# A change to a kernel

A Trainium2 kernel in raw Bass. Each change is traced through the code before it is run; then its result is given, and at the end why.

## The inputs

The reference program's inputs, by name, type and shape:

~~~text
r_dense_features: float32 [2048, 128]
ids: int32 [2048, 26]
tbl_0: float32 [12500, 128]
tbl_1: float32 [125000, 128]
tbl_2: float32 [1000, 128]
tbl_3: float32 [12500, 128]
tbl_4: float32 [1000, 128]
tbl_5: float32 [12500, 128]
tbl_6: float32 [1000, 128]
tbl_7: float32 [1000, 128]
tbl_8: float32 [1000, 128]
tbl_9: float32 [1250, 128]
tbl_10: float32 [1000, 128]
tbl_11: float32 [1250, 128]
tbl_12: float32 [12500, 128]
tbl_13: float32 [1250, 128]
tbl_14: float32 [1000, 128]
tbl_15: float32 [12500, 128]
tbl_16: float32 [1000, 128]
tbl_17: float32 [1250, 128]
tbl_18: float32 [1000, 128]
tbl_19: float32 [12500, 128]
tbl_20: float32 [12500, 128]
tbl_21: float32 [1000, 128]
tbl_22: float32 [12500, 128]
tbl_23: float32 [12500, 128]
tbl_24: float32 [1000, 128]
tbl_25: float32 [1000, 128]
W_top1: float32 [607, 512]
b_top1: float32 [512]
W_top2: float32 [512, 256]
b_top2: float32 [256]
W_top3: float32 [256, 1]
~~~

## The kernel

This version passes the check below. Lines that stand in the diff are not repeated here, as marked.

~~~python
from contextlib import ExitStack
import numpy as np
import concourse.bass as bass
from concourse import mybir
ALU = mybir.AluOpType
ACT = mybir.ActivationFunctionType
# ... lines 7 to 61 stand in the diff
        r1 = sb("r1", [P, M1, TILE], F32)
# ... lines 63 to 85 stand in the diff
        pairs_hi_out = sem("pairs_hi_out")
        pairs_split = sem("pairs_split")
        layer = [sem(f"layer{b}") for b in range(2)]
# ... lines 89 to 324 stand in the diff
~~~

## The check

Each version is built for the chip and then run in the instruction-level simulator with its race detector on. The run must end, and the outputs must be finite and agree with the reference within bounds. A version can fail by a data race, a semaphore race, a deadlock, NaN or inf, wrong values, a read of memory that it has not written, or a refusal by the build. The simulator fills memory that was never written with NaN and refuses most reads of bytes that still belong to an earlier tile. The race detector takes semaphore waits and drains, with what follows from them, as order. Queue order serves between TensorE's matmuls and transposes, except in the row-tile case below; on another engine it does not order a compute instruction's write after an earlier compute instruction's read, whatever the distance. It also counts as data races, when nothing orders them, two engines on one PSUM bank and 32-partition quadrant, reads included; two matmuls from different row tiles of one tiling mode into one bank and quadrant; and two Pool instructions in which different Q7 cores both read or both write the same 16 partitions, the cores being counted from each operand's start partition. A wait on an engine's compute instruction covers its earlier compute instructions. Most reads of SBUF or PSUM bytes last written under another tensor's name are refused, padding included.

## Change 1, to the kernel above

~~~diff
--- before.py
+++ after.py
@@ -7,55 +7,72 @@
 F32 = mybir.dt.float32
 F32R = mybir.dt.float32r
 I32 = mybir.dt.int32
-U32 = mybir.dt.uint32
 P = 128
 FEATURES = 26
 VECTORS = FEATURES + 1
 SLOT = 32
-MOVED = 28
 QUAD = P // SLOT
 GROUPS = 4
-JJ = MOVED // GROUPS
+JJ = -(-VECTORS // GROUPS)
 SUBS = 2
 TILE = SUBS * P
-BLOCKS = (VECTORS + 3) // 4
 BATCHES = 4
 BQ = P // QUAD // BATCHES
 UPPER1, UPPER2 = 512, 256
 M1, M2 = UPPER1 // P, UPPER2 // P
-def block_vectors(b):
-    return range(4 * b, min(4 * b + 4, VECTORS))
-def uses(bank, steps):
-    return (steps - bank + 1) // 2
-def build_dlrm_tower(nc, ids, dense, tables, w1_pairs, w1_dense, b1, w2, b2, w3, eye, out):
+LOOKED_UP = [2, 4, 6, 7, 8, 10]
+GATHERED = [f for f in range(FEATURES) if f not in LOOKED_UP]
+ORDER = LOOKED_UP + GATHERED + [FEATURES]
+NL, NG = len(LOOKED_UP), len(GATHERED)
+CHUNKS = 8
+HALVES = 2
+HC = CHUNKS // HALVES
+LB = NL // 2
+GB = -(-(NG + 1) // 4)
+BLOCKS = LB + SUBS * GB
+ACT_SAMPLES, DVE_SAMPLES = (0, 1, 2), (3,)
+FREE = 1
+BANKS = 2
+def bank_of(block):
+    return block % 2
+def blocks_in(bank, blocks=BLOCKS):
+    return (blocks - bank + 1) // 2
+def gathered_vectors(g):
+    return range(4 * g, min(4 * g + 4, NG + 1))
+STEPS = M1 + M2 + 1
+def build_dlrm_tower(nc, ids, looked_ids, dense, tables, small_tables, w1_pairs, w1_dense, b1, w2, b2, w3, eye,
+                     row_numbers, out):
     tiles = dense.shape[0] // TILE
     ctx = ExitStack()
     with ctx:
         def sb(name, shape, dt):
             return ctx.enter_context(nc.sbuf_tensor(name, shape, dt))
+        def psum(name, shape):
+            return ctx.enter_context(nc.psum_tensor(name, shape, F32))
         def sem(name):
             return ctx.enter_context(nc.semaphore(name))
         w1_raw = sb("w1_raw", [P, JJ, UPPER1], F32)
-        wd_raw = sb("wd_raw", [P, 2, UPPER1], F32)
-        wd_sum = sb("wd_sum", [P, UPPER1], F32)
-        w2_raw = sb("w2_raw", [P, M1, UPPER2], F32)
         w1_hi = sb("w1_hi", [P, JJ, UPPER1], F32R)
         w1_lo = sb("w1_lo", [P, JJ, UPPER1], F32R)
-        wd_hi2 = sb("wd_hi2", [P, UPPER1], F32R)
-        wd_lo2 = sb("wd_lo2", [P, UPPER1], F32R)
+        wd_sum = sb("wd_sum", [P, UPPER1], F32)
         wd_hi = sb("wd_hi", [P, UPPER1], F32R)
+        wd_lo = sb("wd_lo", [P, UPPER1], F32R)
         w2_hi = sb("w2_hi", [P, M1, UPPER2], F32R)
         w2_lo = sb("w2_lo", [P, M1, UPPER2], F32R)
         w3_sb = sb("w3_sb", [P, M2], F32)
         b1_sb = sb("b1_sb", [P, M1], F32)
         b2_sb = sb("b2_sb", [P, M2], F32)
         eye_sb = sb("eye_sb", [P, P], F32)
+        rown_sb = sb("rown_sb", [P, CHUNKS], F32)
+        table_hi = sb("table_hi", [P, NL, CHUNKS, P], F32R)
+        table_lo = sb("table_lo", [P, NL, CHUNKS, P], F32R)
         idx = [sb(f"idx{u}", [P, FEATURES], I32) for u in range(SUBS)]
-        rows = [sb(f"rows{u}", [P, VECTORS, P], F32) for u in range(SUBS)]
-        half = sb("half", [P, P, SLOT], F32R)
-        rest = sb("rest", [P, P, SLOT], F32R)
-        x_half = sb("x_half", [P, TILE], F32R)
-        x_rest = sb("x_rest", [P, TILE], F32R)
+        spread = sb("spread", [P, NL, TILE], I32)
+        onehot = sb("onehot", [P, CHUNKS, TILE], F32R)
+        rows = [sb(f"rows{u}", [P, NG + 1, P], F32) for u in range(SUBS)]
+        vectors = sb("vectors", [P, TILE, SLOT], F32)
+        x_hi = sb("x_hi", [P, TILE], F32R)
+        x_lo = sb("x_lo", [P, TILE], F32R)
         pairs = sb("pairs", [P, JJ, P], F32)
         pairs_hi = sb("pairs_hi", [P, JJ, TILE], F32R)
         pairs_lo = sb("pairs_lo", [P, JJ, TILE], F32R)
@@ -63,23 +80,36 @@
         r1_hi = sb("r1_hi", [P, M1, TILE], F32R)
         r1_lo = sb("r1_lo", [P, M1, TILE], F32R)
         r2 = sb("r2", [P, M2, TILE], F32)
-        y = sb("y", [1, tiles * TILE], F32)
-        ps_t = [ctx.enter_context(nc.psum_tensor(f"ps_t{b}", [P, 4, P], F32)) for b in range(2)]
-        ps_g = [ctx.enter_context(nc.psum_tensor(f"ps_g{b}", [P, BQ, P], F32)) for b in range(2)]
-        ps_h = [ctx.enter_context(nc.psum_tensor(f"ps_h{b}", [P, 512], F32)) for b in range(2)]
-        weights_in = sem("weights_in")
-        eye_in = sem("eye_in")
+        y = sb("y", [1, TILE], F32)
+        stage = vectors[:].rearrange("p s v -> p (s v)")
+        table_raw = stage[:, 0:NL * CHUNKS * P].rearrange("p (f c d) -> p f c d", f=NL, c=CHUNKS)
+        at = NL * CHUNKS * P
+        wd_raw = stage[:, at:at + 2 * UPPER1].rearrange("p (c n) -> p c n", c=2)
+        w2_raw = stage[:, at + 2 * UPPER1:at + 2 * UPPER1 + M1 * UPPER2].rearrange("p (k n) -> p k n", k=M1)
+        ps_v = [psum(f"ps_v{b}", [P, 512]) for b in range(2)]
+        ps_g = [psum(f"ps_g{b}", [P, BQ, P]) for b in range(2)]
+        ps_h = [psum(f"ps_h{b}", [P, 512]) for b in range(2)]
+        constants_in = sem("constants_in")
+        tables_in = sem("tables_in")
+        small_weights_in = sem("small_weights_in")
+        w1_in = sem("w1_in")
+        rounded = sem("rounded")
+        summed = sem("summed")
+        tables_split = sem("tables_split")
         weights_split = sem("weights_split")
-        rounded = sem("rounded")
+        stage_read = sem("stage_read")
         pads_zeroed = sem("pads_zeroed")
         idx_in = [sem(f"idx_in{u}") for u in range(SUBS)]
         dense_in = [sem(f"dense_in{u}") for u in range(SUBS)]
-        gathering = sem("gathering")
         rows_in = [sem(f"rows_in{u}") for u in range(SUBS)]
         rows_used = [sem(f"rows_used{u}") for u in range(SUBS)]
+        gathering = sem("gathering")
+        spread_in = sem("spread_in")
+        onehot_made = sem("onehot_made")
+        onehot_used = sem("onehot_used")
         turned = [sem(f"turned{b}") for b in range(2)]
-        half_out = [sem(f"half_out{b}") for b in range(2)]
-        rest_out = [sem(f"rest_out{b}") for b in range(2)]
+        vectors_out = [sem(f"vectors_out{b}") for b in range(2)]
+        x_hi_out = sem("x_hi_out")
         products = [sem(f"products{b}") for b in range(2)]
         act_moved = sem("act_moved")
         dve_moved = sem("dve_moved")
@@ -89,236 +119,374 @@
         layer_read = [sem(f"layer_read{b}") for b in range(2)]
         r1_split = sem("r1_split")
         stored = sem("stored")
-        STEPS = M1 + M2 + 1
+        y_sent = sem("y_sent")
         block = ctx.enter_context(nc.Block())
         @block.sync
         def _(sp):
-            sp.dma_start(eye_sb[:], eye).then_inc(eye_in, 16)
-            with sp.Fori(0, tiles) as t:
+            def load_spread(t):
+                sp.dma_start(spread[:], looked_ids[:, bass.ds(t * TILE, TILE)].partition_broadcast(P)
+                             ).then_inc(spread_in, 16)
+            def load_idx(t, u):
+                sp.dma_start(idx[u][:], ids[bass.ds(t * TILE + u * P, P), :]).then_inc(idx_in[u], 16)
+            def load_dense(t, u):
+                sp.dma_start(rows[u][:, NG, :], dense[bass.ds(t * TILE + u * P, P), :]
+                             ).then_inc(dense_in[u], 16)
+            def store(t):
+                bank = (STEPS - 1) % 2
+                sp.wait_ge(layer_read[bank], t * blocks_in(bank, STEPS) + (blocks_in(bank, STEPS) + FREE))
+                sp.dma_start(out[bass.ds(t * TILE, TILE), :].rearrange("b o -> o b"), y[:]).then_inc(stored, 16)
+                sp.wait_ge(stored, t * 16 + 16)
+                sp.sem_inc(y_sent, 1)
+            for u in range(SUBS):
+                load_idx(0, u)
+            load_spread(0)
+            sp.dma_start(rown_sb[:], row_numbers).then_inc(constants_in, 16)
+            sp.dma_start(eye_sb[:], eye).then_inc(constants_in, 16)
+            for u in range(SUBS):
+                load_dense(0, u)
+            with sp.Fori(0, tiles - 1) as t:
+                sp.wait_ge(onehot_made, t * (NL * HALVES) + NL * HALVES)
+                load_spread(t + 1)
                 for u in range(SUBS):
-                    sp.wait_ge(rows_in[u], t * (16 * FEATURES))
-                    sp.dma_start(idx[u][:], ids[bass.ds(t * TILE + u * P, P), :]).then_inc(idx_in[u], 16)
-                for u in range(SUBS):
-                    sp.wait_ge(rows_used[u], t)
-                    sp.dma_start(rows[u][:, FEATURES, :],
-                                 dense[bass.ds(t * TILE + u * P, P), :]).then_inc(dense_in[u], 16)
-            sp.wait_ge(layer_read[(STEPS - 1) % 2], tiles * uses((STEPS - 1) % 2, STEPS))
-            sp.dma_start(out.rearrange("b o -> o b"), y[:]).then_inc(stored, 16)
-            sp.wait_ge(stored, 16)
+                    sp.wait_ge(rows_in[u], t * (16 * NG) + 16 * NG)
+                    load_idx(t + 1, u)
+                    sp.wait_ge(rows_used[u], t + (1 + FREE))
+                    load_dense(t + 1, u)
+                store(t)
+            store(tiles - 1)
         @block.gpsimd
         def _(pool):
             with pool.Fori(0, tiles) as t:
                 for u in range(SUBS):
                     pool.wait_ge(idx_in[u], t * 16 + 16)
-                    pool.wait_ge(rows_used[u], t)
+                    pool.wait_ge(rows_used[u], t + FREE)
                     pool.sem_inc(gathering, 1)
-                    for f in range(FEATURES):
+                    for n, f in enumerate(GATHERED):
                         nc.gpsimd.indirect_dma_start(
-                            rows[u][:, f, :], None, tables[f],
+                            rows[u][:, n, :], None, tables[f],
                             bass.IndirectOffsetOnAxis(ap=idx[u][:, f:f + 1], axis=0),
                         ).then_inc(rows_in[u], 16)
         @block.tensor
         def _(pe):
-            pe.wait_ge(eye_in, 16)
-            pe.wait_ge(weights_split, 1)
-            pe.wait_ge(pads_zeroed, 2)
-            with pe.Fori(0, tiles) as t:
-                for u in range(SUBS):
-                    pe.wait_ge(rows_in[u], t * (16 * FEATURES) + 16 * FEATURES)
-                    pe.wait_ge(dense_in[u], t * 16 + 16)
-                    for b in range(BLOCKS):
-                        bank = b % 2
-                        per = uses(bank, BLOCKS)
-                        pe.wait_ge(rest_out[bank], t * (SUBS * per) + (u * per + b // 2))
-                        for n, v in enumerate(block_vectors(b)):
-                            last = nc.tensor.transpose(ps_t[bank][:, n, :], rows[u][:, v, :], eye_sb[:])
-                        last.then_inc(turned[bank], 1)
-                    for bank in range(2):
-                        per = uses(bank, BLOCKS)
-                        pe.wait_ge(rest_out[bank], t * (SUBS * per) + (u + 1) * per)
-                    for k in range(BATCHES):
-                        if k < 2:
-                            pe.wait_ge(act_moved, t * (SUBS * BATCHES) + u * BATCHES)
-                            pe.wait_ge(dve_moved, t * (SUBS * BATCHES) + u * BATCHES)
-                        else:
-                            pe.wait_ge(act_moved, t * (SUBS * BATCHES) + u * BATCHES + k - 1)
-                            pe.wait_ge(dve_moved, t * (SUBS * BATCHES) + u * BATCHES + k - 1)
-                        for q in range(BQ):
-                            s = (k * BQ + q) * QUAD
-                            moving = half[:, s:s + QUAD, 0:MOVED]
-                            to = ps_g[k % 2][:, q, 0:QUAD * MOVED]
-                            nc.tensor.matmul(to, half[:, s:s + QUAD, :].rearrange("p s f -> p (s f)"),
-                                             moving, start=True, stop=False)
-                            last = nc.tensor.matmul(to, rest[:, s:s + QUAD, :].rearrange("p s f -> p (s f)"),
-                                                    moving, start=False, stop=True)
-                        last.then_inc(products[k % 2], 1)
-                def product(step, terms, m=P):
-                    bank = step % 2
-                    pe.wait_ge(layer_read[bank], t * uses(bank, STEPS) + step // 2)
-                    for n, (stationary, moving) in enumerate(terms):
-                        last = nc.tensor.matmul(ps_h[bank][0:m, 0:TILE], stationary, moving,
-                                                start=n == 0, stop=n == len(terms) - 1)
-                    last.then_inc(layer[bank], 1)
-                pe.wait_ge(pairs_split, t * SUBS + SUBS)
+            def bank_free(t, b):
+                bank = bank_of(b)
+                pe.wait_ge(vectors_out[bank], t * blocks_in(bank) + (blocks_in(bank, b) + FREE))
+            def look_up(t, l):
+                b = l // 2
+                if l % 2 == 0:
+                    bank_free(t, b)
+                to = ps_v[bank_of(b)][:, (l % 2) * TILE:(l % 2 + 1) * TILE]
+                for c in range(CHUNKS):
+                    if c % HC == 0:
+                        pe.wait_ge(onehot_made, t * (NL * HALVES) + (l * HALVES + c // HC + 1))
+                    nc.tensor.matmul(to, table_hi[:, l, c, :], onehot[:, c, :], start=c == 0, stop=False)
+                    last = nc.tensor.matmul(to, table_lo[:, l, c, :], onehot[:, c, :],
+                                            start=False, stop=c == CHUNKS - 1)
+                    if c % HC == HC - 1:
+                        last.then_inc(turned[bank_of(b)] if l % 2 and c == CHUNKS - 1 else onehot_used, 1)
+            def turn(t, u):
+                pe.wait_ge(rows_in[u], t * (16 * NG) + 16 * NG)
+                pe.wait_ge(dense_in[u], t * 16 + 16)
+                for g in range(GB):
+                    b = LB + u * GB + g
+                    bank_free(t, b)
+                    for n, v in enumerate(gathered_vectors(g)):
+                        last = nc.tensor.transpose(ps_v[bank_of(b)][:, n * P:(n + 1) * P],
+                                                   rows[u][:, v, :], eye_sb[:])
+                    last.then_inc(turned[bank_of(b)], 1)
+            def multiply_pairs(t, u):
+                for bank in range(2):
+                    pe.wait_ge(vectors_out[bank],
+                               t * blocks_in(bank) + (blocks_in(bank, LB + (u + 1) * GB) + FREE))
+                for k in range(BATCHES):
+                    before = t * (SUBS * BATCHES) + (u * BATCHES + k - 1 + BANKS)
+                    pe.wait_ge(act_moved, before)
+                    pe.wait_ge(dve_moved, before)
+                    for q in range(BQ):
+                        s = u * P + (k * BQ + q) * QUAD
+                        last = nc.tensor.matmul(
+                            ps_g[k % 2][:, q, 0:QUAD * VECTORS],
+                            vectors[:, s:s + QUAD, :].rearrange("p s v -> p (s v)"),
+                            vectors[:, s:s + QUAD, 0:VECTORS], start=True, stop=True)
+                    last.then_inc(products[k % 2], 1)
+            def tower_step(t, step, terms, m=P):
+                bank = step % 2
+                pe.wait_ge(layer_read[bank], t * blocks_in(bank, STEPS) + (step // 2 + FREE))
+                for n, (stationary, moving) in enumerate(terms):
+                    last = nc.tensor.matmul(ps_h[bank][0:m, 0:TILE], stationary, moving,
+                                            start=n == 0, stop=n == len(terms) - 1)
+                last.then_inc(layer[bank], 1)
+            def three(w_hi, w_lo, a_hi, a_lo):
+                return [(w_hi, a_hi), (w_lo, a_hi), (w_hi, a_lo)]
+            def layer1(t):
+                pe.wait_ge(pairs_split, t * SUBS + (SUBS + FREE))
                 for m in range(M1):
                     c = slice(m * P, m * P + P)
-                    terms = [(wd_hi2[:, c], x_half[:]), (wd_lo2[:, c], x_half[:]), (wd_hi[:, c], x_rest[:])]
+                    terms = three(wd_hi[:, c], wd_lo[:, c], x_hi[:], x_lo[:])
                     for k in range(JJ):
-                        terms += [(w1_hi[:, k, c], pairs_hi[:, k, :]), (w1_lo[:, k, c], pairs_hi[:, k, :]),
-                                  (w1_hi[:, k, c], pairs_lo[:, k, :])]
-                    product(m, terms)
+                        terms += three(w1_hi[:, k, c], w1_lo[:, k, c], pairs_hi[:, k, :], pairs_lo[:, k, :])
+                    tower_step(t, m, terms)
+            def layer2(t):
                 pe.wait_ge(r1_split, t * M1 + M1)
                 for m in range(M2):
                     c = slice(m * P, m * P + P)
                     terms = []
                     for k in range(M1):
-                        terms += [(w2_hi[:, k, c], r1_hi[:, k, :]), (w2_lo[:, k, c], r1_hi[:, k, :]),
-                                  (w2_hi[:, k, c], r1_lo[:, k, :])]
-                    product(M1 + m, terms)
-                for m in range(M2):
-                    step = M1 + m
-                    pe.wait_ge(layer_read[step % 2], t * uses(step % 2, STEPS) + step // 2 + 1)
-                product(M1 + M2, [(w3_sb[:, m:m + 1], r2[:, m, :]) for m in range(M2)], m=1)
-        def moved(k, s, g):
-            frm = ps_g[k % 2][SLOT * s:SLOT * s + SLOT, :, s * MOVED + g:(s + 1) * MOVED:GROUPS]
+                        terms += three(w2_hi[:, k, c], w2_lo[:, k, c], r1_hi[:, k, :], r1_lo[:, k, :])
+                    tower_step(t, M1 + m, terms)
+            def layer3(t):
+                for step in range(M1, M1 + M2):
+                    pe.wait_ge(layer_read[step % 2], t * blocks_in(step % 2, STEPS) + (step // 2 + 1 + FREE))
+                tower_step(t, M1 + M2, [(w3_sb[:, m:m + 1], r2[:, m, :]) for m in range(M2)], m=1)
+            def subtiles(t):
+                for u in range(SUBS):
+                    turn(t, u)
+                    multiply_pairs(t, u)
+            pe.wait_ge(constants_in, 16 * 2)
+            pe.wait_ge(tables_split, 1)
+            pe.wait_ge(pads_zeroed, 1)
+            for l in range(NL):
+                look_up(0, l)
+            pe.wait_ge(weights_split, 1)
+            with pe.Fori(0, tiles - 1) as t:
+                subtiles(t)
+                for l in range(0, NL - 2):
+                    look_up(t + 1, l)
+                layer1(t)
+                look_up(t + 1, NL - 2)
+                layer2(t)
+                look_up(t + 1, NL - 1)
+                layer3(t)
+            subtiles(tiles - 1)
+            layer1(tiles - 1)
+            layer2(tiles - 1)
+            layer3(tiles - 1)
+        def block_places(b):
+            bank = ps_v[bank_of(b)]
+            if b < LB:
+                return (bank[:].rearrange("p (v s) -> p v s", v=2),
+                        vectors[:, :, 2 * b:2 * b + 2].rearrange("p s v -> p v s"))
+            u, g = divmod(b - LB, GB)
+            n, first = len(gathered_vectors(g)), NL + 4 * g
+            return (bank[:, 0:n * P].rearrange("p (v s) -> p v s", v=n),
+                    vectors[:, u * P:(u + 1) * P, first:first + n].rearrange("p s v -> p v s"))
+        def share(k, s, g):
+            n = len(range(g, VECTORS, GROUPS))
+            frm = ps_g[k % 2][SLOT * s:SLOT * s + SLOT, :, s * VECTORS + g:(s + 1) * VECTORS:GROUPS]
             first = k * BQ * QUAD + s
-            to = pairs[SLOT * g:SLOT * g + SLOT, :, first:first + (BQ - 1) * QUAD + 1:QUAD]
+            to = pairs[SLOT * g:SLOT * g + SLOT, 0:n, first:first + (BQ - 1) * QUAD + 1:QUAD]
             return to, frm.rearrange("p q j -> p j q")
         @block.scalar
         def _(act):
-            act.dma_start(w1_raw[:], w1_pairs.rearrange("k p n -> p k n")).then_inc(weights_in, 16)
-            act.dma_start(wd_raw[:], w1_dense.rearrange("c p n -> p c n")).then_inc(weights_in, 16)
-            act.dma_start(w2_raw[:], w2.rearrange("(k p) n -> p k n", p=P)).then_inc(weights_in, 16)
-            act.dma_start(w3_sb[:], w3).then_inc(weights_in, 16)
-            act.dma_start(b1_sb[:], b1).then_inc(weights_in, 16)
-            act.dma_start(b2_sb[:], b2).then_inc(weights_in, 16)
-            act.wait_ge(weights_in, 16 * 6)
-            act.wait_ge(pads_zeroed, 2)
-            with act.Fori(0, tiles) as t:
-                for u in range(SUBS):
-                    for b in range(BLOCKS):
-                        bank, n = b % 2, len(block_vectors(b))
-                        per = uses(bank, BLOCKS)
-                        act.wait_ge(turned[bank], t * (SUBS * per) + (u * per + b // 2 + 1))
-                        if b == BLOCKS - 1:
-                            nc.scalar.activation(x_half[:, u * P:(u + 1) * P], ps_t[bank][:, n - 1, :],
-                                                 ACT.Copy, scale=0.5)
-                        nc.scalar.activation(half[:, :, 4 * b:4 * b + n].rearrange("p s f -> p f s"),
-                                             ps_t[bank][:, 0:n, :], ACT.Copy, scale=0.5
-                                             ).then_inc(half_out[bank], 1)
-                    act.wait_ge(pairs_split, t * SUBS + u)
-                    for k in range(BATCHES):
-                        act.wait_ge(products[k % 2], t * (SUBS * 2) + (u * 2 + k // 2 + 1))
-                        for s in range(0, 2):
-                            for g in range(GROUPS):
-                                last = nc.scalar.copy(*moved(k, s, g))
-                        last.then_inc(act_moved, 1)
-                    act.wait_ge(act_moved, t * (SUBS * BATCHES) + (u + 1) * BATCHES)
-                    act.wait_ge(dve_moved, t * (SUBS * BATCHES) + (u + 1) * BATCHES)
-                    nc.scalar.copy(pairs_hi[:, :, u * P:(u + 1) * P], pairs[:]).then_inc(pairs_hi_out, 1)
-                for m in range(M1):
-                    bank = m % 2
-                    act.wait_ge(layer[bank], t * uses(bank, STEPS) + (m // 2 + 1))
-                    nc.scalar.activation(r1[:, m, :], ps_h[bank][:, 0:TILE], ACT.Relu, bias=b1_sb[:, m:m + 1])
-                    nc.scalar.activation(r1_hi[:, m, :], ps_h[bank][:, 0:TILE], ACT.Relu,
-                                         bias=b1_sb[:, m:m + 1]).then_inc(layer_read[bank], 1)
-                for m in range(M2):
-                    step = M1 + m
-                    bank = step % 2
-                    act.wait_ge(layer[bank], t * uses(bank, STEPS) + (step // 2 + 1))
-                    nc.scalar.activation(r2[:, m, :], ps_h[bank][:, 0:TILE], ACT.Relu,
-                                         bias=b2_sb[:, m:m + 1]).then_inc(layer_read[bank], 1)
-                step = M1 + M2
+            def blocks_out(t, some):
+                for b in some:
+                    if bank_of(b) == 0:
+                        act.wait_ge(turned[0], t * blocks_in(0) + (blocks_in(0, b) + 1))
+                        frm, to = block_places(b)
+                        nc.scalar.copy(to, frm).then_inc(vectors_out[0], 1)
+            def subtile(t, u):
+                blocks_out(t, range(LB + u * GB, LB + (u + 1) * GB))
+                b = LB + (u + 1) * GB - 1
+                act.wait_ge(vectors_out[bank_of(b)], t * blocks_in(bank_of(b)) + (blocks_in(bank_of(b), b) + 1 + FREE))
+                nc.scalar.copy(x_hi[:, u * P:(u + 1) * P], vectors[:, u * P:(u + 1) * P, VECTORS - 1]
+                               ).then_inc(x_hi_out, 1)
+                act.sem_inc(rows_used[u], 1)
+                act.wait_ge(pairs_split, t * SUBS + (u + FREE))
+                for k in range(BATCHES):
+                    act.wait_ge(products[k % 2], t * (SUBS * 2) + (u * 2 + k // 2 + 1))
+                    for s in ACT_SAMPLES:
+                        for g in range(GROUPS):
+                            last = nc.scalar.copy(*share(k, s, g))
+                    last.then_inc(act_moved, 1)
+                act.wait_ge(act_moved, t * (SUBS * BATCHES) + ((u + 1) * BATCHES + BANKS))
+                act.wait_ge(dve_moved, t * (SUBS * BATCHES) + ((u + 1) * BATCHES + BANKS))
+                nc.scalar.copy(pairs_hi[:, :, u * P:(u + 1) * P], pairs[:]).then_inc(pairs_hi_out, 1)
+            def layer_out(t, step):
                 bank = step % 2
-                act.wait_ge(layer[bank], t * uses(bank, STEPS) + (step // 2 + 1))
-                nc.scalar.copy(y[0:1, bass.ds(t * TILE, TILE)], ps_h[bank][0:1, 0:TILE]).then_inc(layer_read[bank], 1)
+                act.wait_ge(layer[bank], t * blocks_in(bank, STEPS) + (step // 2 + 1))
+                frm = ps_h[bank][:, 0:TILE]
+                if step < M1:
+                    bias = b1_sb[:, step:step + 1]
+                    nc.scalar.activation(r1[:, step, :], frm, ACT.Relu, bias=bias)
+                    last = nc.scalar.activation(r1_hi[:, step, :], frm, ACT.Relu, bias=bias)
+                elif step < M1 + M2:
+                    m = step - M1
+                    last = nc.scalar.activation(r2[:, m, :], frm, ACT.Relu, bias=b2_sb[:, m:m + 1])
+                else:
+                    act.wait_ge(y_sent, t + FREE)
+                    last = nc.scalar.copy(y[:], ps_h[bank][0:1, 0:TILE])
+                last.then_inc(layer_read[bank], 1)
+            for u in range(SUBS):
+                act.sem_inc(rows_used[u], FREE)
+            act.sem_inc(vectors_out[0], FREE)
+            act.sem_inc(act_moved, BANKS)
+            for bank in range(2):
+                act.sem_inc(layer_read[bank], FREE)
+            act.dma_start(table_raw, small_tables).then_inc(tables_in, 16)
+            act.dma_start(wd_raw, w1_dense).then_inc(small_weights_in, 16)
+            act.dma_start(w2_raw, w2.rearrange("(k p) n -> p k n", p=P)).then_inc(small_weights_in, 16)
+            act.dma_start(w3_sb[:], w3).then_inc(small_weights_in, 16)
+            act.dma_start(b1_sb[:], b1).then_inc(small_weights_in, 16)
+            act.dma_start(b2_sb[:], b2).then_inc(small_weights_in, 16)
+            act.dma_start(w1_raw[:], w1_pairs).then_inc(w1_in, 16)
+            act.wait_ge(tables_in, 16)
+            for l in range(NL):
+                nc.scalar.copy(table_hi[:, l], table_raw[:, l]).then_inc(rounded, 1)
+            act.wait_ge(small_weights_in, 16 * 5)
+            nc.scalar.copy(w2_hi[:], w2_raw).then_inc(rounded, 1)
+            act.wait_ge(summed, 1)
+            nc.scalar.copy(wd_hi[:], wd_sum[:]).then_inc(rounded, 1)
+            act.wait_ge(w1_in, 16)
+            nc.scalar.copy(w1_hi[:], w1_raw[:]).then_inc(rounded, 1)
+            act.wait_ge(stage_read, 1)
+            act.wait_ge(pads_zeroed, 1)
+            blocks_out(0, range(0, LB))
+            with act.Fori(0, tiles - 1) as t:
+                subtile(t, 0)
+                subtile(t, 1)
+                blocks_out(t + 1, range(0, LB - 1))
+                for step in range(M1):
+                    layer_out(t, step)
+                layer_out(t, M1)
+                layer_out(t, M1 + 1)
+                blocks_out(t + 1, range(LB - 1, LB))
+                layer_out(t, M1 + M2)
+            subtile(tiles - 1, 0)
+            subtile(tiles - 1, 1)
+            for step in range(STEPS):
+                layer_out(tiles - 1, step)
         @block.vector
         def _(dve):
-            nc.vector.memset(half[:, :, VECTORS:SLOT].bitcast(F32), 0.0).then_inc(pads_zeroed, 1)
-            nc.vector.memset(rest[:, :, VECTORS:SLOT].bitcast(F32), 0.0).then_inc(pads_zeroed, 1)
-            dve.wait_ge(weights_in, 16 * 6)
-            nc.vector.tensor_tensor(wd_sum[:], wd_raw[:, 0, :], wd_raw[:, 1, :], ALU.add).then_inc(rounded, 1)
-            nc.vector.tensor_scalar(w1_hi[:], w1_raw[:], 2.0, None, ALU.mult).then_inc(rounded, 1)
-            nc.vector.tensor_copy(w2_hi[:], w2_raw[:]).then_inc(rounded, 1)
-            dve.wait_ge(rounded, 3)
-            nc.vector.tensor_copy(wd_hi[:], wd_sum[:])
-            nc.vector.tensor_scalar(wd_hi2[:], wd_sum[:], 2.0, None, ALU.mult).then_inc(rounded, 1)
-            nc.vector.scalar_tensor_tensor(out=w1_lo[:], in0=w1_raw[:], scalar=2.0, in1=w1_hi[:].bitcast(F32),
-                                           op0=ALU.mult, op1=ALU.subtract)
-            nc.vector.tensor_tensor(w2_lo[:], w2_raw[:], w2_hi[:].bitcast(F32), ALU.subtract)
-            dve.wait_ge(rounded, 4)
-            nc.vector.scalar_tensor_tensor(out=wd_lo2[:], in0=wd_sum[:], scalar=2.0, in1=wd_hi2[:].bitcast(F32),
-                                           op0=ALU.mult, op1=ALU.subtract).then_inc(weights_split, 1)
-            with dve.Fori(0, tiles) as t:
-                for u in range(SUBS):
-                    for b in range(BLOCKS):
-                        bank, n = b % 2, len(block_vectors(b))
-                        per = uses(bank, BLOCKS)
-                        dve.wait_ge(half_out[bank], t * (SUBS * per) + (u * per + b // 2 + 1))
-                        last = nc.vector.scalar_tensor_tensor(
-                            out=rest[:, :, 4 * b:4 * b + n].rearrange("p s f -> p f s"),
-                            in0=half[:, :, 4 * b:4 * b + n].bitcast(F32).rearrange("p s f -> p f s"),
-                            scalar=-2.0, in1=ps_t[bank][:, 0:n, :], op0=ALU.mult, op1=ALU.add)
-                        if b < BLOCKS - 1:
-                            last.then_inc(rest_out[bank], 1)
-                    last.then_inc(rows_used[u], 1)
-                    nc.vector.scalar_tensor_tensor(
-                        out=x_rest[:, u * P:(u + 1) * P], in0=x_half[:, u * P:(u + 1) * P].bitcast(F32),
-                        scalar=-2.0, in1=ps_t[bank][:, n - 1, :], op0=ALU.mult, op1=ALU.add
-                    ).then_inc(rest_out[bank], 1)
-                    for k in range(BATCHES):
-                        dve.wait_ge(products[k % 2], t * (SUBS * 2) + (u * 2 + k // 2 + 1))
-                        for s in range(2, QUAD):
-                            for g in range(GROUPS):
-                                last = nc.vector.tensor_copy(*moved(k, s, g))
-                        last.then_inc(dve_moved, 1)
-                    dve.wait_ge(pairs_hi_out, t * SUBS + (u + 1))
-                    nc.vector.tensor_tensor(pairs_lo[:, :, u * P:(u + 1) * P], pairs[:],
-                                            pairs_hi[:, :, u * P:(u + 1) * P].bitcast(F32), ALU.subtract
-                                            ).then_inc(pairs_split, 1)
+            def half_used(t, l, h):
+                if l % 2 and h == HALVES - 1:
+                    bank = bank_of(l // 2)
+                    dve.wait_ge(turned[bank], t * blocks_in(bank) + (blocks_in(bank, l // 2) + 1))
+                else:
+                    dve.wait_ge(onehot_used, t * (NL * HALVES - LB) + (l * HALVES - l // 2 + h + 1))
+            def make_onehot(t, l, first=False):
+                for h in range(HALVES):
+                    if l:
+                        half_used(t, l - 1, h)
+                    elif not first:
+                        half_used(t - 1, NL - 1, h)
+                    for c in range(h * HC, (h + 1) * HC):
+                        last = nc.vector.tensor_scalar(onehot[:, c, :], spread[:, l, :], rown_sb[:, c:c + 1],
+                                                       None, ALU.is_equal)
+                    last.then_inc(onehot_made, 1)
+            def blocks_out(t, some):
+                for b in some:
+                    if bank_of(b) == 1:
+                        dve.wait_ge(turned[1], t * blocks_in(1) + (blocks_in(1, b) + 1))
+                        frm, to = block_places(b)
+                        nc.vector.tensor_copy(to, frm).then_inc(vectors_out[1], 1)
+            def subtile(t, u):
+                blocks_out(t, range(LB + u * GB, LB + (u + 1) * GB))
+                dve.wait_ge(x_hi_out, t * SUBS + (u + 1))
+                nc.vector.tensor_tensor(x_lo[:, u * P:(u + 1) * P], vectors[:, u * P:(u + 1) * P, VECTORS - 1],
+                                        x_hi[:, u * P:(u + 1) * P].bitcast(F32), ALU.subtract)
+                for k in range(BATCHES):
+                    dve.wait_ge(products[k % 2], t * (SUBS * 2) + (u * 2 + k // 2 + 1))
+                    for s in DVE_SAMPLES:
+                        for g in range(GROUPS):
+                            last = nc.vector.tensor_copy(*share(k, s, g))
+                    last.then_inc(dve_moved, 1)
+                dve.wait_ge(pairs_hi_out, t * SUBS + (u + 1))
+                nc.vector.tensor_tensor(pairs_lo[:, :, u * P:(u + 1) * P], pairs[:],
+                                        pairs_hi[:, :, u * P:(u + 1) * P].bitcast(F32), ALU.subtract
+                                        ).then_inc(pairs_split, 1)
+            def split_r1(t, m):
+                dve.wait_ge(layer_read[m % 2], t * blocks_in(m % 2, STEPS) + (m // 2 + 1 + FREE))
+                nc.vector.tensor_tensor(r1_lo[:, m, :], r1[:, m, :], r1_hi[:, m, :].bitcast(F32),
+                                        ALU.subtract).then_inc(r1_split, 1)
+            dve.sem_inc(vectors_out[1], FREE)
+            dve.sem_inc(dve_moved, BANKS)
+            dve.sem_inc(pairs_split, FREE)
+            nc.vector.memset(pairs[SLOT * (GROUPS - 1):P, JJ - 1, :], 0.0)
+            dve.wait_ge(tables_in, 16)
+            for l in range(NL):
+                dve.wait_ge(rounded, l + 1)
+                last = nc.vector.tensor_tensor(table_lo[:, l], table_raw[:, l], table_hi[:, l].bitcast(F32), ALU.subtract)
+            last.then_inc(tables_split, 1)
+            dve.wait_ge(small_weights_in, 16 * 5)
+            nc.vector.tensor_tensor(wd_sum[:], wd_raw[:, 0, :], wd_raw[:, 1, :], ALU.add).then_inc(summed, 1)
+            dve.wait_ge(rounded, NL + 1)
+            nc.vector.tensor_tensor(w2_lo[:], w2_raw, w2_hi[:].bitcast(F32), ALU.subtract).then_inc(stage_read, 1)
+            dve.wait_ge(stage_read, 1)
+            nc.vector.memset(vectors[:, :, VECTORS:SLOT], 0.0).then_inc(pads_zeroed, 1)
+            dve.wait_ge(constants_in, 16 * 2)
+            dve.wait_ge(spread_in, 16)
+            make_onehot(0, 0, first=True)
+            make_onehot(0, 1)
+            dve.wait_ge(rounded, NL + 2)
+            nc.vector.tensor_tensor(wd_lo[:], wd_sum[:], wd_hi[:].bitcast(F32), ALU.subtract)
+            for l in range(2, NL):
+                make_onehot(0, l)
+            dve.wait_ge(rounded, NL + 3)
+            blocks_out(0, range(0, LB))
+            nc.vector.tensor_tensor(w1_lo[:], w1_raw[:], w1_hi[:].bitcast(F32), ALU.subtract).then_inc(weights_split, 1)
+            with dve.Fori(0, tiles - 1) as t:
+                subtile(t, 0)
+                dve.wait_ge(spread_in, t * 16 + 32)
+                make_onehot(t + 1, 0)
+                subtile(t, 1)
+                for l in range(1, NL - 2):
+                    make_onehot(t + 1, l)
+                blocks_out(t + 1, range(0, LB - 1))
+                make_onehot(t + 1, NL - 2)
                 for m in range(M1):
-                    bank = m % 2
-                    dve.wait_ge(layer_read[bank], t * uses(bank, STEPS) + (m // 2 + 1))
-                    nc.vector.tensor_tensor(r1_lo[:, m, :], r1[:, m, :], r1_hi[:, m, :].bitcast(F32),
-                                            ALU.subtract).then_inc(r1_split, 1)
+                    split_r1(t, m)
+                make_onehot(t + 1, NL - 1)
+                blocks_out(t + 1, range(LB - 1, LB))
+            subtile(tiles - 1, 0)
+            subtile(tiles - 1, 1)
+            for m in range(M1):
+                split_r1(tiles - 1, m)
 def pair_rows():
-    at = np.full((JJ, GROUPS, SLOT), -1)
-    pair = P + FEATURES
-    for i in range(VECTORS):
-        for j in range(i + 1, VECTORS):
-            if j == FEATURES:
-                row = P + i
-            else:
-                row, pair = pair, pair + 1
-            at[j // GROUPS, j % GROUPS, i] = row
-            at[i // GROUPS, i % GROUPS, j] = row
-    return at.reshape(JJ, P)
+    row = {}
+    at = P + FEATURES
+    for i in range(FEATURES):
+        row[i, FEATURES] = P + i
+        for j in range(i + 1, FEATURES):
+            row[i, j] = at
+            at += 1
+    where = np.full((JJ, GROUPS, SLOT), -1)
+    for j in range(VECTORS):
+        for i in range(j):
+            where[j // GROUPS, j % GROUPS, i] = row[min(ORDER[i], ORDER[j]), max(ORDER[i], ORDER[j])]
+    return where.reshape(JJ, P)
 def kernel(**inputs):
     import concourse.bacc as bacc
     from concourse.bass_utils import run_bass_kernel_spmd
     a = {k: np.asarray(v) for k, v in inputs.items()}
-    at = pair_rows()
+    where = pair_rows()
     w1 = a["W_top1"]
     w1_pairs = np.zeros((JJ, P, UPPER1), w1.dtype)
-    w1_pairs[at >= 0] = w1[at[at >= 0]]
+    w1_pairs[where >= 0] = w1[where[where >= 0]]
+    small = np.zeros((NL, CHUNKS * P, P), np.float32)
+    for l, f in enumerate(LOOKED_UP):
+        small[l, :len(a[f"tbl_{f}"])] = a[f"tbl_{f}"]
     data = {
         "ids": a["ids"],
+        "looked_ids": np.ascontiguousarray(a["ids"][:, LOOKED_UP].T),
         "dense": a["r_dense_features"],
-        "w1_pairs": w1_pairs,
-        "w1_dense": np.stack([w1[:P], w1[-P:]]),
+        "small_tables": np.ascontiguousarray(small.reshape(NL, CHUNKS, P, P).transpose(2, 0, 1, 3)),
+        "w1_pairs": np.ascontiguousarray(w1_pairs.transpose(1, 0, 2)),
+        "w1_dense": np.stack([w1[:P], w1[-P:]], axis=1),
         "b1": np.ascontiguousarray(a["b_top1"].reshape(M1, P).T),
         "w2": a["W_top2"],
         "b2": np.ascontiguousarray(a["b_top2"].reshape(M2, P).T),
         "w3": np.ascontiguousarray(a["W_top3"].reshape(M2, P).T),
         "eye": np.eye(P, dtype=np.float32),
+        "row_numbers": np.arange(CHUNKS * P, dtype=np.float32).reshape(CHUNKS, P).T.copy(),
     }
-    for f in range(FEATURES):
+    for f in GATHERED:
         data[f"tbl_{f}"] = a[f"tbl_{f}"]
     nc = bacc.Bacc("TRN2", target_bir_lowering=False, num_devices=1)
     d = {k: nc.dram_tensor(f"in_{k}", v.shape, mybir.dt.from_np(v.dtype), kind="ExternalInput").ap()
          for k, v in data.items()}
     out = nc.dram_tensor("out_y", (a["ids"].shape[0], 1), F32, kind="ExternalOutput").ap()
-    build_dlrm_tower(nc, d["ids"], d["dense"], [d[f"tbl_{f}"] for f in range(FEATURES)], d["w1_pairs"],
-                     d["w1_dense"], d["b1"], d["w2"], d["b2"], d["w3"], d["eye"], out)
+    build_dlrm_tower(nc, d["ids"], d["looked_ids"], d["dense"], {f: d[f"tbl_{f}"] for f in GATHERED}, d["small_tables"],
+                     d["w1_pairs"], d["w1_dense"], d["b1"], d["w2"], d["b2"], d["w3"], d["eye"],
+                     d["row_numbers"], out)
     r = run_bass_kernel_spmd(nc, [{f"in_{k}": v for k, v in data.items()}], core_ids=[0])
     return r.results[0]["out_y"]
~~~

### Trace

1. Hunks in order.
   - Constants: `JJ` becomes 7 from 27 vectors. Six tables are looked up by one-hot matmul, so NL=6, NG=20, LB=3, GB=6, BLOCKS=15, FREE=1, BANKS=2.
   - Buffers: `vectors`, `onehot`, `spread`, `table_hi/lo`, and `stage` views inside `vectors`; `y` shrinks to one tile.
   - PSUM: `ps_v` replaces `ps_t`.
   - Semaphores: `y_sent`, `spread_in`, `onehot_*`, `vectors_out`, `x_hi_out`, `stage_read` and others are new.
   - Queues: sync stores per tile; pool gathers 20 tables; tensor, scalar and vector are rewritten with waits raised by FREE or BANKS.
   - Host: data is repacked to match.

2. Space. Bytes per partition:
   - three w1 tensors 43008, wd 6144, w2 8192, small constants 8+16+8+512+32=576;
   - tables 49152, idx 208, spread 6144, onehot 8192, rows 21504, vectors 32768;
   - x 2048, pairs 3584, pairs_hi/lo 14336, r1 set 12288, r2 2048, y 1024.

   The sum is 211216. Padding of the few odd sizes adds about 112, giving 211328. The Trainium skill's SBUF page puts usable space near 208 KiB, 212992, so about 1.6 KiB is left. PSUM: `ps_v` 2 banks, `ps_g` 8*128*4=4096 bytes, 2 banks each, so 4, and `ps_h` 2. That is 8 of 8. Both fit.

3. Do the stage views stay inside `vectors`? 6*8*128=6144, plus 1024, plus 4*256=1024, is 8192 = 256*32. Exact, and under the same tensor name. Is a stage byte overwritten before it is read? The `table_hi` and `w2_hi` copies increment `rounded`. The vector queue waits `rounded` to NL+1 before `w2_lo`, which increments `stage_read`. The pad memset follows `dve.wait_ge(stage_read, 1)`, and scalar waits `stage_read` and `pads_zeroed` before its first `blocks_out`. Ordered on both engines.

4. One-hot counts. `onehot_used` gets two per table, less one for each odd l, so 9 per tile. For l=1, h=0 the wait is 1*2-0+0+1=3; for l=2, h=0 it is 4-1+1=4. Both match the increments. The odd last half is waited through `turned`: for l=5 that is bank 0, count 1+1=2, the third lookup block being the second on bank 0. Consistent, so the rewrite of `onehot` is held until the matmuls have read it.

5. Block counts. Bank 0 holds 8 blocks a tile and bank 1 holds 7. Block 8: `blocks_in(0,8)`=4, so scalar waits `vectors_out[0]` at 4+1+1=6, which is the FREE unit plus its own fifth copy. That block holds one vector at slot 6+20=26, the dense one, and `x_hi` reads slot 26. `rows_used` is raised by a plain `sem_inc`, a sequencer instruction. Can it run ahead of the reads of `rows`? The readers are TensorE transposes, and scalar has already waited `turned[0]` for block 8, which covers them. It holds.

6. PSUM sharing. Scalar takes samples 0 to 2 and vector takes sample 3 of `ps_g`, so different quadrants. `ps_v` bank 0 is drained by scalar only, bank 1 by vector only. `ps_h` is drained by scalar only. TensorE rewrites `ps_g[k % 2]` at `before`: for u=0, k=2 this is 3, which is 2 seeded units plus one batch moved. Batch 0 is out, so no conflict.

7. `pairs` across subtiles. Could the vector queue's u=1 copies overwrite `pairs` while its own u=0 `pairs_lo` reads it? The products for u=1 follow TensorE's wait on `vectors_out[1]` for u=1 blocks, and those copies come after `pairs_lo` on the vector queue. The wait covers the earlier read. Scalar is held by `pairs_split`. The row that g=3 never writes, `pairs[96:128, 6, :]`, is zeroed first, and the later `dve_moved` wait covers it.

8. The FREE seeds. Every wait that adds FREE or BANKS needs a starting increment, so each is matched to its seed.
   - `rows_used[u]`: `act.sem_inc(rows_used[u], FREE)`.
   - `vectors_out[0]`, `act_moved`, both `layer_read`: seeded by scalar.
   - `vectors_out[1]`, `dve_moved`, `pairs_split`: seeded by vector.
   - `y_sent`: scalar waits `act.wait_ge(y_sent, t + FREE)`. The only increment is `sp.sem_inc(y_sent, 1)` at the end of `store`. The sync prologue runs `load_idx`, `load_spread`, two constants and `load_dense`, with no `sem_inc`. Pool increments only `gathering`; TensorE has no `sem_inc`. The third hunk shows all five queues whole, so no seed stands in an omitted line.

9. Follow `y_sent` at t=0. Scalar reaches `layer_out(0, 6)`, waits `layer[0]`, then waits `y_sent` at 0+1=1. The value is 0. Sync must reach `sp.sem_inc(y_sent, 1)` in `store(0)`. There bank=(7-1)%2=0, `blocks_in(0,7)`=4, and the wait is `layer_read[0]` at 0*4+4+1=5. Its increments so far are the seed 1 and steps 0, 2 and 4, which make 4. The fifth is step 6, `last.then_inc(layer_read[bank], 1)` on the `y` copy, which stands after the blocked wait on scalar's queue. Scalar waits for sync and sync for scalar.

10. Can any other path raise either count? Odd steps go to `layer_read[1]`, and no other queue increments `layer_read[0]`. If `tiles` were 1, the trailing `store(0)` and `layer_out(0, 6)` carry the same numbers. The cycle does not depend on timing.

11. Is this point reached? Sync in trip 0 waits `onehot_made` at 12, which the vector prologue supplies. Then `rows_in` at 320 and `rows_used` at 2 come from the first tile. Vector makes tile 1's one-hots from `spread_in` 32, already loaded. TensorE runs layers 1 to 3 with `layer_read` at step 6 needing 3+1=4, which is met. All queues reach the first store.

12. Remaining places. `spread` reload waits for all 12 one-hot halves, and the `idx` reload waits for all 20 gathers. Operands: F32R with F32R in the lookups and layers, F32 with F32 in the transposes and pair products. `tensor_scalar` reads int32 ids with an fp32 per-partition scalar, exact at these sizes; the Trainium skill says each input is converted on load. The names `U32` and `MOVED` have no user left.

13. Weighing. No race or refusal was found on the way to the first tile's output. The missing seed of `y_sent` leaves scalar and sync waiting on each other in the first tile, on every schedule. The forecast is a deadlock.

Verdict before the run: it deadlocks (chance of passing: 3 in 100).

### Result

The version deadlocked.

~~~text
DeadlockException: Deadlock detected!
simulate(): machine quiescent with 15 timeline(s) still parked — deadlock:
  Core 0: ACT waits for SP, SP waits for ACT.
  The program has branches, so an instruction said to be still to come may never run.
  Core 0: ACT is stuck at I-1403 (TensorCopy, kernel.py:317): y_sent (Sem139) is 0 and must be >= 1. SP I-123 (EventSemaphore, just before kernel.py:137) would add 1, but comes 3 instructions after I-1952, where SP is stuck; 1 more instruction would add to it.
  Core 0: SP is stuck at I-1952 (FusedRegOps, just before kernel.py:137): layer_read0 (Sem135) is 4 and must be >= 5. ACT I-1375 (Activation, kernel.py:311) adds 1 on each pass of its loop, and ACT is stuck in that loop at I-1403; 7 more instructions would add to it.
  Core 0: PE is stuck at I-431 (Matmult, kernel.py:194): vec
~~~

## Trying a fix

Steps 8 to 10 found this fault. ACT at line 317 wants `y_sent` at 1 and it is 0; SP wants `layer_read0` at 5 and it is 4. A repair supplies the FREE unit for the initially free `y`; the sync queue, which makes every other increment of `y_sent`, is the natural place.

~~~diff
--- before.py
+++ after.py
@@ -140,4 +140,5 @@
             for u in range(SUBS):
                 load_idx(0, u)
+            sp.sem_inc(y_sent, FREE)
             load_spread(0)
             sp.dma_start(rown_sb[:], row_numbers).then_inc(constants_in, 16)
~~~

The seed lets scalar write `y` for tile 0, which raises `layer_read[0]` to 5 and releases the store. Tile t then needs t + 1 units: the seed plus t finished stores, so `y` is never rewritten before its DMA has landed. The seed and later increments share one queue, and no space changes. The risk is a second fault from tile 1 onward that the deadlock hid; recounting the waits and operand lifetimes there shows none. Chance of passing: 91 in 100.

The patched version passed the check.

The pass confirms the seed; it does not prove each rewritten wait separately, and the patched version was not run on a chip. The patch cures the fault: it grants the first use of `y` and adds no wait. Reuse of `y` from tile 1 onward is still held until the preceding store has landed. Nothing is given up, and the printed code shows no other place to mend.

## Why change 1 failed

The deciding rule comes from the code: a wait of `t + FREE` counts a free slot that must be granted before the first trip, as every other semaphore waited on in this way is. Before the change `y` had `tiles * TILE` elements, each tile wrote its own slice, and one store followed them all, so no reuse had to be held.

A chip (not run) would hang too, since two queues wait on counts that only the other can raise.

The trace in hindsight. Steps 8 to 10 decided the case and hold in their finding: the seeds were matched to the waits, and the cycle was closed with the right counts.

Step 8 is false in one clause: "Pool increments only `gathering`". Pool's gathers also carry `.then_inc(rows_in[u], 16)`, 320 per subtile and tile. Neither semaphore is `y_sent`, so the finding stands.

Step 12 is false for one layer: it gives F32R with F32R for the layers, but `layer3` multiplies `w3_sb` by `r2`, and both are declared F32. The two dtypes still match, so the forecast does not change.

Step 1 says that `JJ` becomes 7; it was 7 already, from 28 over 4, and only its formula changed.

The result confirms step 11 as far as scalar reaching the first `y` copy and sync reaching the first store. The recounts of space (211216 bytes), one-hot counts and block counts hold. The pass of the patched version agrees with step 13, which found no race or refusal on the way to the first output.

To carry over. When a change shifts waits by a free-slot constant, list each semaphore so waited on and find the increment that grants the constant before the first trip. Where none exists, check whether the only increment lies behind the waiter's own later signal.
